# A change to a kernel

A Trainium2 kernel in raw Bass. Each change is traced through the code before it is run; then its result is given, and at the end why.

## The inputs

The reference program's inputs, by name, type and shape:

~~~text
x: float32 [64, 64, 128]
ctx_1024: float32 [64, 64, 128]
mask_BxS2_ik1: int32 [64, 64]
L0_attn_W_qkv: float32 [384, 128]
L0_attn_W_proj: float32 [128, 128]
L0_xattn_Wq: float32 [128, 128]
L0_xattn_bq: float32 [128]
L0_xattn_Wk: float32 [128, 128]
L0_xattn_bk: float32 [128]
L0_xattn_Wv: float32 [128, 128]
L0_xattn_bv: float32 [128]
L0_xattn_Wo: float32 [128, 128]
L0_xattn_bo: float32 [128]
L0_xattn_temperature: float32 [16, 1, 1]
L0_ffn_router_w: float32 [8, 128]
L0_ffn_router_b: float32 [8]
L0_ffn_gate_w: float32 [8, 512, 128]
L0_ffn_up_w: float32 [8, 512, 128]
L0_ffn_down_w: float32 [8, 128, 512]
L1_attn_Wq: float32 [128, 1024]
L1_attn_Wk: float32 [128, 1024]
L1_attn_Wv: float32 [128, 1024]
L1_attn_Wo: float32 [1024, 128]
L1_attn_bo: float32 [128]
L1_ffn_clip_x: float32 [1]
L1_ffn_clip_down: float32 [1]
L1_ffn_w_gate: float32 [352, 128]
L1_ffn_w_up: float32 [352, 128]
L1_ffn_w_down: float32 [128, 352]
~~~

## The kernel

This version passes the check below. Parts that the changes do not touch are left out, as marked.

~~~python
from contextlib import ExitStack
import numpy as np
import concourse.bass as bass
from concourse import mybir
P = 128
B, T, C = 64, 64, 128
NU = B * T // P
H = 16
D0 = C // H
EPS = 1e-5
NEG = -1e30
F32 = mybir.dt.float32
# ... lines 13 to 17 left out
AX = mybir.AxisListType
# ... lines 19 to 34 left out
    for blk in range(n_blocks - 3, n_blocks):
# ... lines 36 to 43 left out
    for blk in range(n_blocks - 3, n_blocks):
        step(blk, blk % 2, prev=True, nxt=n_blocks - 1 - blk)
    epilogue()
def wait_here(eng, sem, value, passed):
    eng.wait_ge(sem, value)
    eng.sem_inc(passed, 1)
def all_statistics(nc, dve, k, stats, mv, var_eps, stats_done, var_ready):
    for reads, write in ((k.X, lambda u: nc.vector.bn_stats(stats[:, u, :], k.X[:, u, :])),
# ... lines 52 to 55 left out
        dve.wait_ge(stats_done, 1 if reads is k.X else 2)
# ... lines 57 to 62 left out
    for blk in range(n_blocks):
# ... lines 64 to 67 left out
    for blk in range(2):
        step(blk, blk % 2, prev=blk > 0, nxt=2)
    with eng.Fori(1, n_blocks // 2 - 1) as i:
        step(i * 2, 0, prev=True, nxt=2)
        step(i * 2 + 1, 1, prev=True, nxt=2)
    for blk in range(n_blocks - 2, n_blocks):
        step(blk, blk % 2, prev=True, nxt=n_blocks - 1 - blk)
    epilogue()
def narrow_attention_phase(nc, k):
    UB = 4
    NB = NU // UB
# ... lines 79 to 85 stand in the diff
    VW = 2 * D0 + 2
    d = k.d
    with ExitStack() as ctx:
        def sb(name, shape, dt=F32):
            return ctx.enter_context(nc.sbuf_tensor(f"n_{name}", shape, dt))
        def ps(name, shape):
            return ctx.enter_context(nc.psum_tensor(f"n_{name}_ps", shape, F32))
        def sem(name):
            return nc.alloc_semaphore(f"n_{name}")
        narrowed = [(dst, sb(f"staged_{name}", list(dst.shape)), name)
                    for dst, name in ((k.causal_keys, "c_causal_keys"), (k.causal_queries, "c_causal_queries"),
                                      (k.identb, "c_ident"), (k.of_batch, "c_of_batch"))]
        wq = [sb(f"wq{i}", [P, C]) for i in range(2)]
        wk = [sb(f"wk{i}", [P, C]) for i in range(2)]
        wv = [sb(f"wv{i}", [P, 2, C // 2]) for i in range(2)]
        wo = [sb(f"wo{i}", [P, C]) for i in range(2)]
        bq = sb("bq", [P, 1])
        bk = sb("bk", [P, 1])
        bv = sb("bv", [P, 1])
        bo = sb("bo", [1, C])
        bias_row = sb("bias_row", [P, C])
# ... lines 107 to 113 stand in the diff
        var_eps = sb("var_eps", [P, UB])
        minus_half = sb("minus_half", [P, UB])
        rstd = sb("rstd", [P, UB])
        xn = sb("xn", [P, UB, C])
# ... lines 118 to 124 stand in the diff
        ET = sb("ET", [P, 2, PAIRS * P])
# ... lines 126 to 132 stand in the diff
        rw = sb("rw", [P, NE])
        stats2 = sb("stats2", [P, UB, 6])
        mv2 = sb("mv2", [P, UB, 2])
        var2_eps = sb("var2_eps", [P, UB])
        rstd2 = sb("rstd2", [P, UB])
        centre2 = sb("centre2", [P, UB])
        xn2 = sb("xn2", [P, 2, UB, C])
        x2T = sb("x2T", [P, TOK])
        stats2_done = sem("stats2_done")
        var2_ready = sem("var2_ready")
        rstd2_ready = sem("rstd2_ready")
# ... lines 144 to 179 left out
        max_done = sem("max_done")
        d_ready = sem("d_ready")
        e_ready = sem("e_ready")
        et_ps = sem("et_ps")
        et_ready = sem("et_ready")
        pv_ps = sem("pv_ps")
        rsum_ready = sem("rsum_ready")
        o_ready = sem("o_ready")
        oT_ps = sem("oT_ps")
        oT_ready = sem("oT_ready")
        y_ps = sem("y_ps")
        x_done = sem("x_done")
# ... lines 192 to 197 stand in the diff
        def rows_of(nb):
            return nb % NB if isinstance(nb, int) else nb
        def run(eng, prologue, step, epilogue):
            prologue()
            step(0, 0, prev=False, nxt=2)
            looped[0] = False
            with eng.Fori(0, NB // 2 - 2) as i:
                step(i * 2 + 1, 1, prev=True, nxt=2)
                step(i * 2 + 2, 0, prev=True, nxt=2)
            for blk in range(NB - 3, ALL):
                step(blk, blk % 2, prev=True, nxt=min(2, ALL - 1 - blk))
            epilogue()
        def run_loops(eng, prologue, step, epilogue):
# ... lines 211 to 222 left out
            for blk in range(ALL - 2, ALL):
                step(blk, blk % 2, prev=True, nxt=ALL - 1 - blk)
            epilogue()
        def later(number, least):
            return not isinstance(number, int) or number >= least
# ... lines 228 to 230 left out
        def _(sp):
            x_blocks = d["x"].rearrange("(u r) t d -> (r t) u d", r=2)
            def load_x(nb):
                sp.dma_start(k.X[:, nb * UB:(nb + 1) * UB, :], x_blocks[:, nb * UB:(nb + 1) * UB, :]).then_inc(x_in[nb], 16)
            def load_ctx(nb):
                sp.dma_start(ctxT[:, nb % 2, :], d["ctxT"][:, (nb - NB) * TOK:(nb - NB + 1) * TOK]).then_inc(ctx_in[nb % 2], 16)
            def keep_rows(nb):
                i = nb - NB
                sp.wait_ge(xn2_ready, i + 1)
                rows = k.xn_rows[i * TOK:(i + 1) * TOK, :].rearrange("(u t) c -> t u c", t=P)
                sp.dma_start(rows, xn2[:, i % 2]).then_inc(kept[i % 2], 16)
# ... lines 242 to 260 left out
            for blk in range(NB, ALL):
                if blk + 2 < ALL:
# ... lines 263 to 266 left out
            for nb in range(ALL - 2, ALL):
# ... lines 268 to 271 left out
        def _(pool):
            def power(nb):
                pool.wait_ge(var_ready, nb + 1)
                nc.gpsimd.tensor_tensor(rstd[:], var_eps[:], minus_half[:], ALU.pow).then_inc(rstd_ready, 1)
            def power2(nb):
                i = nb - NB
                pool.wait_ge(var2_ready, i + 1)
                if i >= 1:
                    pool.wait_ge(xn2_ready, i)
                nc.gpsimd.tensor_tensor(rstd2[:], var2_eps[:], minus_half[:], ALU.pow).then_inc(rstd2_ready, 1)
            def spread_k(nb, p):
                if later(nb, 2):
# ... lines 284 to 290 stand in the diff
                last.then_inc(kx_ready, 1)
            def add_bias(blk):
                if is_cross(blk):
                    if blk == NB:
                        pool.wait_ge(bias_ready, 1)
                    pool.wait_ge(xn_ready, blk + 1)
                    x = k.X[:, bass.ds(rows_of(blk) * UB, UB), :]
                    nc.gpsimd.tensor_tensor(x, x, bias_row[:].unsqueeze(1).broadcast_to([P, UB, C]), ALU.add)\
                        .then_inc(x_biased, 1)
            def prologue():
                nc.gpsimd.memset(minus_half[:], -0.5).then_inc(half_set, 1)
                nc.gpsimd.memset(VB[:], 0.0).then_inc(v_zeroed, 1)
                pool.wait_ge(v_zeroed, 1)
                for r in range(2):
                    one = VB[64 * r:64 * r + 64, :, :, 2 * D0 + r:2 * D0 + r + 1]
# ... lines 306 to 320 left out
            run(pool, prologue, step, lambda: power2(ALL - 1))
        @block.tensor
        def _(pe):
# ... lines 324 to 328 left out
            def project_k(nb, p, rel):
                cross = is_cross(nb)
                pe.wait_ge(xnT_ready, nb + 1)
                if cross:
                    pe.wait_ge(ctx_in[p], (rel // 2 + 1) * 16)
                src = ctxT[:, p, :] if cross else xnT[:]
                nc.tensor.matmul(G_ps[:], wk[cross][:], src, start=True, stop=True).then_inc(k_ps, 1)
# ... lines 336 to 338 left out
            def project_v(nb, p):
                cross = is_cross(nb)
                pe.wait_ge(qT_ready, nb + 1)
                for ub in range(BB):
                    tok = slice(ub * T, (ub + 1) * T)
                    src = ctxT[:, p, tok] if cross else xnT[:, tok]
                    for r in range(2):
                        mm = nc.tensor.matmul(G_ps[64 * r:64 * r + 64, ub * T:(ub + 1) * T], src, wv[cross][:, r, :],
                                              start=True, stop=True)
                mm.then_inc(v_ps, 1)
            def scores(blk, u, p):
                n_ = blk * UB + u
                cross = is_cross(blk)
                if u == 0:
                    pe.wait_ge(kx_ready, blk + 1)
                    if isinstance(blk, int) and blk == 0:
# ... lines 355 to 374 stand in the diff
                pe.wait_ge(e_ready, n_ + 1)
                if later(n_, 1):
                    pe.wait_ge(et_ready, n_)
                for j in range(PAIRS):
                    mm = nc.tensor.transpose(ET_ps[:, j * P:(j + 1) * P], E[:, u % 2, j * P:(j + 1) * P], k.ident[:])
                mm.then_inc(et_ps, 1)
            def weigh_values(blk, u, p):
                n_ = blk * UB + u
                if u == 0:
                    pe.wait_ge(v_ready, blk + 1)
                pe.wait_ge(et_ready, n_ + 1)
# ... lines 386 to 403 left out
            def turn_x2(i, p, bank):
                pe.wait_ge(xn2_ready, i + 1)
                for u in range(UB):
                    mm = nc.tensor.transpose(bank[:, u * P:(u + 1) * P], xn2[:, p, u, :], k.ident[:])
                mm.then_inc(x2T_ps, 1)
            def logits(i, bank):
                pe.wait_ge(x2T_ready, i + 1)
                for u in range(UB):
                    mm = nc.tensor.matmul(bank[:, u * NE:(u + 1) * NE], x2T[:, u * P:(u + 1) * P], rw[:],
                                          start=True, stop=True)
                mm.then_inc(l_ps, 1)
            def bias_product():
# ... lines 416 to 418 left out
                nc.tensor.matmul(PV_ps[:, 0:C], bv[:, 0:1].broadcast_to([P, P]), wo[1][:], start=True, stop=False)
# ... lines 420 to 433 left out
            def step(blk, p, prev, nxt, rel=None):
                if rel is None:
                    rel = blk - NB
                cross = is_cross(blk)
                routed = cross and (not isinstance(blk, int) or blk >= NB + 2)
                for u in range(UB):
# ... lines 440 to 449 left out
                    if isinstance(blk, int) and blk == NB - 2 and u == 1:
                        bias_product()
                    if u == 3 and routed:
                        logits(rel - 2, G_ps)
                    if u == 3 and nxt == 2 and not cross:
# ... lines 455 to 461 left out
                    if u == 2 and routed:
                        pe.wait_ge(x_done, blk)
                        turn_x2(rel - 2, p, G_ps)
                    if u == 3 and nxt == 2 and cross:
                        if routed:
                            pe.wait_ge(l_ready, rel - 1)
                        else:
                            pe.wait_ge(x_done, blk)
                        transpose_x(blk + 2)
                    if isinstance(blk, int) and blk == NB - 2 and u == 1:
                        pe.wait_ge(bias_ready, 1)
                    weigh_values(blk, u, p)
                    if u == 0 and nxt:
                        project_v(blk + 1, 1 - p)
                    if u == 1 and prev:
                        project_o(blk - 1)
# ... lines 478 to 490 stand in the diff
            def evacuate_xT(nb):
                act.wait_ge(xnT_ps, nb + 1)
                if later(nb, 1):
                    act.wait_ge(v_ps, nb)
                nc.scalar.activation(xnT[:], G_ps[:], ACT.Copy).then_inc(xnT_ready, 1)
            def evacuate_k(nb):
                act.wait_ge(k_ps, nb + 1)
                if later(nb, 1):
                    act.wait_ge(kx_ready, nb)
                if is_cross(nb):
# ... lines 501 to 503 left out
            def evacuate_q(nb, p):
# ... lines 505 to 507 left out
                if is_cross(nb):
                    if nb == NB:
                        act.wait_ge(q_tables, 3)
                    nc.scalar.activation(QT[:, p, :], G_ps[:], ACT.Identity, bias=qbias[:, 0:1], scale=qscale[:, 0:1])\
                        .then_inc(qT_ready, 1)
                else:
                    nc.scalar.activation(QT[:, p, :], G_ps[:], ACT.Copy).then_inc(qT_ready, 1)
            def evacuate_v(nb, p):
# ... lines 516 to 518 left out
                for r in range(2):
                    half = slice(64 * r, 64 * r + 64)
                    last = nc.scalar.activation(VB[half, p, :, D0 * r:D0 * (r + 1)],
                                                G_ps[half, :].rearrange("p (g e) -> p g e", e=D0), ACT.Copy)
# ... lines 523 to 528 left out
            def normalise2(nb):
# ... lines 530 to 534 left out
                for u in range(UB):
                    last = nc.scalar.activation(xn2[:, i % 2, u, :], k.X[:, i * UB + u, :], ACT.Identity,
                                                bias=centre2[:, u:u + 1], scale=rstd2[:, u:u + 1])
                last.then_inc(xn2_ready, 1)
            def evacuate_x2T(nb, bank):
                i = nb - NB
                act.wait_ge(x2T_ps, i + 1)
                if i >= 1:
                    act.wait_ge(l_ps, i)
                nc.scalar.activation(x2T[:], bank, ACT.Copy).then_inc(x2T_ready, 1)
            def keep_logits(nb, bank):
                i = nb - NB
                act.wait_ge(l_ps, i + 1)
                nc.scalar.activation(k.LG[:, i * UB:(i + 1) * UB, :], bank[:, 0:UB * NE].rearrange("p (u e) -> p u e", e=NE),
                                     ACT.Copy).then_inc(l_ready, 1)
            def exponentials(blk, u):
                act.wait_ge(d_ready, blk * UB + u + 1)
                nc.scalar.activation(E[:, u % 2, :], E[:, u % 2, :], ACT.Exp,
                                     scale=1.0 if is_cross(blk) else float(D0) ** -0.5).then_inc(e_ready, 1)
# ... lines 554 to 559 left out
            def prologue():
                w = "L0_attn_"
                act.dma_start(k.ident[:], d["c_ident"]).then_inc(ident_in, 16)
                for dst, name in ((wk[0], w + "wkT"), (wq[0], w + "wqT"), (of_head, "c_of_head"), (wv[0], w + "wvT"),
# ... lines 564 to 579 left out
            def step(blk, p, prev, nxt):
                cross = is_cross(blk)
                routed = cross and blk >= NB + 2
                for u in range(UB):
                    if isinstance(blk, int) and blk == NB - 2 and u == 1:
# ... lines 585 to 590 left out
                    if u == 3 and nxt == 2 and not cross:
                        evacuate_xT(blk + 2)
                    if u == 3 and routed:
                        keep_logits(blk - 2, G_ps[:])
                    if u + 1 < UB or nxt:
                        evacuate_e(*ahead(blk, u, p, 1)[:2])
                    if u == 3 and nxt == 2 and cross:
                        evacuate_xT(blk + 2)
                    if u == 2 and routed:
                        evacuate_x2T(blk - 2, G_ps[:])
                    if u + LAG < UB or nxt:
                        exponentials(*ahead(blk, u, p, LAG)[:2])
                    if u == 0 and nxt:
                        evacuate_v(blk + 1, 1 - p)
                    if u == 1 and routed:
                        normalise2(blk - 2)
                    if u == 3 and nxt == 2:
                        evacuate_k(blk + 2)
# ... lines 609 to 620 stand in the diff
            def statistics(nb):
                if isinstance(nb, int) and nb < 2:
                    dve.wait_ge(x_in[nb], 16)
                if is_cross(nb):
                    dve.wait_ge(x_done, nb - (NB - 1))
                for u in range(UB):
                    last = nc.vector.bn_stats(stats[:, u, :], k.X[:, rows_of(nb) * UB + u, :])
                last.then_inc(stats_done, 1)
                wait_here(dve, stats_done, nb * 2 + 1, passed)
                for u in range(UB):
                    last = nc.vector.bn_aggr(mv[:, u, :], stats[:, u, :])
                last.then_inc(stats_done, 1)
                dve.wait_ge(stats_done, nb * 2 + 2)
                nc.vector.tensor_scalar(var_eps[:], mv[:, :, 1], EPS, None, ALU.add).then_inc(var_ready, 1)
            def normalise(nb):
                dve.wait_ge(rstd_ready, nb + 1)
                if later(nb, 1):
                    dve.wait_ge(xnT_ps, nb)
                for u in range(UB):
                    last = nc.vector.tensor_scalar(xn[:, u, :], k.X[:, rows_of(nb) * UB + u, :], mv[:, u, 0:1], rstd[:, u:u + 1],
                                                   ALU.subtract, ALU.mult)
                last.then_inc(xn_ready, 1)
# ... lines 643 to 655 stand in the diff
                dve.wait_ge(pv_ps, n_ + 1)
                pv = PV_ps[:, 0:PAIRS * VW].rearrange("p (j w) -> p j w", w=VW)
                nc.vector.reciprocal(rsum[:].rearrange("p (j r) -> p j r", r=2), pv[:, :, 2 * D0:VW]).then_inc(rsum_ready, 1)
                dve.wait_ge(rsum_ready, n_ + 1)
                if u == 0 and later(blk, 2):
                    dve.wait_ge(oT_ps, blk - 1)
                nc.vector.tensor_tensor(O[:, p, u, :].rearrange("p (j r e) -> p j r e", j=PAIRS, r=2),
                                        pv[:, :, 0:2 * D0].rearrange("p j (r e) -> p j r e", r=2),
                                        rsum[:].rearrange("p (j r) -> p j r", r=2).unsqueeze(3)
                                        .broadcast_to([P, PAIRS, 2, D0]), ALU.mult).then_inc(o_ready, 1)
            def spread_half(nb):
# ... lines 667 to 673 stand in the diff
                i = nb - NB
                dve.wait_ge(x_done, nb + 1)
                for u in range(UB):
                    last = nc.vector.bn_stats(stats2[:, u, :], k.X[:, i * UB + u, :])
                last.then_inc(stats2_done, 1)
                dve.wait_ge(stats2_done, i * 2 + 1)
                for u in range(UB):
                    last = nc.vector.bn_aggr(mv2[:, u, :], stats2[:, u, :])
                last.then_inc(stats2_done, 1)
                dve.wait_ge(stats2_done, i * 2 + 2)
# ... lines 684 to 691 left out
            def add_residual(blk):
# ... lines 693 to 695 left out
                x = k.X[:, bass.ds(rows_of(blk) * UB, UB), :]
                nc.vector.tensor_tensor(x, G_ps[:].rearrange("p (u c) -> p u c", u=UB), x, ALU.add).then_inc(x_done, 1)
            def query_tables():
# ... lines 699 to 701 left out
                nc.vector.tensor_scalar(qscale[:], temp[:], float(D0) ** -0.5, None, ALU.mult).then_inc(q_tables, 1)
# ... lines 703 to 717 left out
            def step(blk, p, prev, nxt):
                cross = is_cross(blk)
                for u in range(UB):
# ... lines 721 to 730 left out
                    if isinstance(blk, int) and blk == NB - 2 and u == 0:
                        query_tables()
                    if cross and u == 0 and blk >= NB + 2:
                        centres2(blk - 2)
                    normalise_o(blk, u, p)
                    if cross and u == 3 and blk >= NB + 1 and nxt:
# ... lines 737 to 739 left out
            def epilogue():
                add_residual(ALL - 1)
                statistics2(ALL - 1)
                centres2(ALL - 1)
# ... lines 744 to 748 left out
    def sb(name, shape, dt=F32):
        return ctx.enter_context(nc.sbuf_tensor(f"m0_{name}", shape, dt))
# ... lines 751 to 773 left out
def plan_phase(nc, k):
# ... lines 775 to 781 left out
    with ExitStack() as ctx:
        def sb(name, shape, dt=F32):
            return ctx.enter_context(nc.sbuf_tensor(f"p_{name}", shape, dt))
        def ps(name):
            return ctx.enter_context(nc.psum_tensor(f"p_{name}_ps", [P, 512], F32))
# ... lines 787 to 812 left out
        token_ps = ps("token")
        place_ps = ps("place")
        count_ps = ps("count")
        expert_ps = ps("expert")
# ... lines 817 to 830 left out
        def _(pe):
# ... lines 832 to 838 left out
            for h in range(2):
                mm = nc.tensor.matmul(place_ps[:, 0:W], unit_count[:, h:h + 1].broadcast_to([P, P]), k.units_ahead[:, h, :],
# ... lines 841 to 863 left out
        def _(dve):
# ... lines 865 to 870 left out
            by_unit = lambda ap: ap.unsqueeze(2).broadcast_to([P, NU, NE])
            by_expert = lambda ap: ap.unsqueeze(1).broadcast_to([P, NU, NE])
# ... lines 873 to 875 left out
            for i, logits in enumerate((LG, rest)):
                chained(nc.vector.tensor_reduce(best[:, i], logits[:], AX.X, ALU.max))
                chained(tt(eq[:], logits[:], by_unit(best[:, i]), ALU.is_equal))
                chained(tt(eq[:], eq[:], by_expert(rank[:]), ALU.mult))
                chained(nc.vector.tensor_reduce(who[:, i], eq[:], AX.X, ALU.max))
# ... lines 881 to 897 left out
            chained(tt(ahead_of[:], tiles_f[:].unsqueeze(1).broadcast_to([P, NE, NE]),
                       k.experts_ahead[:].rearrange("p (e f) -> p e f", f=NE), ALU.mult))
            chained(nc.vector.tensor_reduce(base[:], ahead_of[:], AX.X, ALU.add))
# ... lines 901 to 905 left out
            nc.vector.tensor_reduce(expert_col[:], past[:], AX.X, ALU.add).then_inc(column_ready, 1)
            chained(tt(place[:].rearrange("p (u e) -> p u e", e=NE), place_ps[:, 0:N].rearrange("p (u e) -> p u e", e=NE),
                       by_expert(base_rows[:]), ALU.add))
            chained(tt(picked[:], hot[:], place[:].rearrange("p (u e) -> p u e", e=NE).unsqueeze(1)
                       .broadcast_to([P, 2, NU, NE]), ALU.mult))
            chained(nc.vector.tensor_reduce(slot_f[:], picked[:], AX.X, ALU.add))
# ... lines 912 to 932 left out
def expert_phase(nc, k):
# ... lines 934 to 938 left out
    with ExitStack() as ctx:
        def sb(name, shape, dt=F32):
            return ctx.enter_context(nc.sbuf_tensor(f"e_{name}", shape, dt))
        def ps(name):
            return ctx.enter_context(nc.psum_tensor(f"e_{name}_ps", [P, 512], F32))
# ... lines 944 to 953 left out
        xT_ps = ps("xT")
        G_ps = [ps(f"G{i}") for i in range(2)]
        U_ps = [ps(f"U{i}") for i in range(2)]
        Y_ps = [ps(f"Y{i}") for i in range(2)]
# ... lines 958 to 969 left out
        passed = sem("passed")
        block = ctx.enter_context(nc.Block())
        def later(t, least):
            return not isinstance(t, int) or t >= least
# ... lines 974 to 982 left out
        def _(sp):
            def body(t, j, left):
                p = j % 2
                wait_here(sp, y_ready, t + 1, passed)
# ... lines 987 to 1084 left out
        def _(pool):
            def body(t, j, left):
                wait_here(pool, where_ready, t + 1, passed)
# ... lines 1088 to 1091 left out
def wide_attention_phase(nc, k):
    UB = 2
    NB = NU // UB
    BB = 2 * UB
    TOK = UB * P
    D1 = 64
    G = H // 4
    GH = 4
# ... lines 1100 to 1103 left out
    with ExitStack() as ctx:
        def sb(name, shape, dt=F32):
            return ctx.enter_context(nc.sbuf_tensor(f"{n}_{name}", shape, dt))
        def ps(name, shape):
            return ctx.enter_context(nc.psum_tensor(f"{n}_{name}_ps", shape, F32))
# ... lines 1109 to 1133 left out
        row_max = sb("row_max", [P, 2, GH * UB])
        row_sum = sb("row_sum", [P, 2, GH * UB])
        rsum = sb("rsum", [P, 2, GH * UB])
        E = sb("E", [P, 2, GH * P])
        ET = sb("ET", [P, 2, GH * P])
        OT = sb("OT", [P, 2, UB, 2, P])
        VQ_ps = ps("VQ", [P, 2, 512])
        V_ps = VQ_ps[:, 0, :]
        Q_ps = VQ_ps[:, 1, :]
        KE_ps = ps("KE", [P, 512])
        Y_ps = ps("Y", [P, 512])
        S_ps = ps("S", [P, GH, 512])
# ... lines 1146 to 1169 left out
        d_ready = sem("d_ready")
# ... lines 1171 to 1180 left out
        passed = sem("passed")
# ... lines 1182 to 1185 left out
        def later(number, least):
            return not isinstance(number, int) or number >= least
        def at_most_all(number):
            return min(number, ITEMS) if isinstance(number, int) else number
# ... lines 1190 to 1195 left out
        def _(pool):
# ... lines 1197 to 1201 left out
            def rotate(dst, src):
                nc.gpsimd.tensor_tensor(dst[:, 0, :], src[:, 0, 0, :], src[:, 1, 1, :], ALU.subtract)
                return nc.gpsimd.tensor_tensor(dst[:, 1, :], src[:, 1, 0, :], src[:, 0, 1, :], ALU.add)
# ... lines 1205 to 1216 left out
            def normalise_e(blk, g):
                n_ = blk * G + g
                pool.wait_ge(rsum_ready, n_ + 1)
                e = E[:, g % 2, :].rearrange("p (j t) -> p j t", t=T)
                nc.gpsimd.tensor_tensor(e, e, rsum[:, g % 2, :].unsqueeze(2).broadcast_to([P, GH * UB, T]), ALU.mult)\
                    .then_inc(en_ready, 1)
            def add_bias(blk):
                pool.wait_ge(xn_ready, blk + 1)
                x = k.X[:, bass.ds(blk * UB, UB), :]
                nc.gpsimd.tensor_tensor(x, x, bias_row[:].unsqueeze(1).broadcast_to([P, UB, C]), ALU.add)\
                    .then_inc(x_biased, 1)
            def gather(nb, j, p):
                i, u = j // UB, j % UB
                if j == 0:
                    if later(nb, 2):
                        pool.wait_ge(combined, (nb - 1) * 2)
                    wait_here(pool, where_ready, nb + 1, passed)
# ... lines 1234 to 1269 left out
        def _(pe):
            def transpose_x(nb):
                pe.wait_ge(xn_ready, nb + 1)
                if later(nb, 1):
                    pe.wait_ge(d_ready, nb * G - 2)
                for u in range(UB):
                    mm = nc.tensor.transpose(S_ps[:, 0, u * P:(u + 1) * P], xn[:, u, :], k.ident[:])
# ... lines 1277 to 1307 left out
            def scores(blk, g):
                n_ = blk * G + g
                pe.wait_ge(rq_ready, n_ + 1)
                if later(n_, 1):
                    pe.wait_ge(d_ready, n_)
                if g == 2:
                    pe.wait_ge(xnT_ready, min(blk + 2, NB) if isinstance(blk, int) else blk + 2)
                wait_here(pe, rk_ready, n_ + 1, passed)
                for h in range(GH):
                    half = slice(64 * (h % 2), 64 * (h % 2) + 64)
                    for b in range(2):
                        nc.tensor.matmul(S_ps[64 * b:64 * b + 64, h, 0:P], k.causal_queries[half, 0:T], k.causal_keys[half, 0:P],
                                         start=True, stop=False)
                for a in range(2):
                    for u in range(UB):
                        for b in range(2):
                            tok = slice((2 * b + u) * T, (2 * b + u + 1) * T)
                            for h in range(GH):
                                rows = slice(32 * h, 32 * h + 32)
                                mm = nc.tensor.matmul(S_ps[64 * b:64 * b + 64, h, u * T:(u + 1) * T], RQ[rows, g % 2, a, tok],
                                                      RK[rows, g % 2, a, tok], start=False, stop=(a == 1 and u == UB - 1))
                mm.then_inc(s_ps, 1)
            def transpose_e(blk, g):
# ... lines 1331 to 1333 left out
                for h in range(GH):
                    mm = nc.tensor.transpose(KE_ps[:, h * P:(h + 1) * P], E[:, g % 2, h * P:(h + 1) * P], k.ident[:])
                mm.then_inc(et_ps, 1)
            def weigh_values(blk, g):
# ... lines 1338 to 1340 left out
                wait_here(pe, pq_ready, at_most_all(n_ + 4), passed)
                for j in range(2):
                    for b in range(2):
                        for u in range(UB):
                            rows = slice(64 * u, 64 * u + 64)
                            for r in range(2):
                                h = 2 * j + r
                                mm = nc.tensor.matmul(VQ_ps[64 * r:64 * r + 64, u, j * P + b * T:j * P + (b + 1) * T],
                                                      V[rows, g % 2, b, h * D1:(h + 1) * D1],
                                                      ET[rows, g % 2, h * P + b * T:h * P + (b + 1) * T], start=True, stop=True)
# ... lines 1351 to 1397 left out
        def _(act):
            def normalise(nb):
# ... lines 1400 to 1402 left out
                for u in range(UB):
                    last = nc.scalar.activation(xn[:, u, :], k.X[:, nb * UB + u, :], ACT.Identity,
# ... lines 1405 to 1411 left out
            def evacuate_xT(nb):
# ... lines 1413 to 1416 left out
                nc.scalar.activation(xnT[:].rearrange("c (b u t) -> c u b t", b=2, u=UB),
                                     S_ps[:, 0, 0:TOK].rearrange("c (u b t) -> c u b t", u=UB, b=2), ACT.Copy)\
# ... lines 1419 to 1425 left out
            def exponentials(blk, g):
                act.wait_ge(d_ready, blk * G + g + 1)
                nc.scalar.activation(E[:, g % 2, :], E[:, g % 2, :], ACT.Exp, scale=SCALE).then_inc(e_ready, 1)
# ... lines 1429 to 1475 left out
        def _(dve):
            def combine(nb, i, p):
                if i == 1:
                    wait_here(dve, combined, nb * 2 + 1, passed)
                dve.wait_ge(got[p][i], (nb // 2 + 1) * (16 * UB))
                for u in range(UB):
                    x = k.X[:, nb * UB + u, :]
# ... lines 1483 to 1486 left out
            def statistics(nb):
                wait_here(dve, combined, nb * 2 + 2, passed)
                for u in range(UB):
                    last = nc.vector.bn_stats(stats[:, u, :], k.X[:, nb * UB + u, :])
                last.then_inc(stats_done, 1)
                wait_here(dve, stats_done, nb * 2 + 1, passed)
# ... lines 1493 to 1503 left out
            def products(bank, dst):
                src = bank.rearrange("p (r t) -> p r t", t=T)
                for i, table in enumerate((cos, sin)):
                    last = nc.vector.tensor_tensor(dst[:, i].rearrange("p a (b t) -> p (a b) t", t=T), src,
                                                   table[:].unsqueeze(1).broadcast_to([P, 2 * BB, T]), ALU.mult)
# ... lines 1509 to 1521 left out
            def subtract_max(blk, g):
                n_ = blk * G + g
                dve.wait_ge(s_ps, n_ + 1)
                src = S_ps[:, :, 0:P].rearrange("p h (u t) -> p h u t", t=T)
                top = row_max[:, g % 2, :].rearrange("p (h u) -> p h u", u=UB)
                nc.vector.tensor_reduce(top, src, AX.X, ALU.max).then_inc(max_ready, 1)
# ... lines 1528 to 1530 left out
                nc.vector.tensor_tensor(E[:, g % 2, :].rearrange("p (h u t) -> p h u t", u=UB, t=T), src,
                                        top.unsqueeze(3).broadcast_to([P, GH, UB, T]), ALU.subtract).then_inc(d_ready, 1)
            def reciprocals(blk, g):
                n_ = blk * G + g
                dve.wait_ge(e_ready, n_ + 1)
                nc.vector.tensor_reduce(row_sum[:, g % 2, :], E[:, g % 2, :].rearrange("p (j t) -> p j t", t=T), AX.X, ALU.add)\
# ... lines 1537 to 1541 left out
            def add_residual(blk):
                dve.wait_ge(x_biased, blk + 1)
                dve.wait_ge(y_ps, (blk + 1) * G)
                x = k.X[:, bass.ds(blk * UB, UB), :]
# ... lines 1546 to 1587 left out
def tail_phase(nc, k):
    UB = 4
    NB = NU // UB
    BB = 2 * UB
    TOK = UB * P
    I = k.d["L1_ffn_w_down"].shape[1]
# ... lines 1594 to 1599 left out
    with ExitStack() as ctx:
        def sb(name, shape, dt=F32):
            return ctx.enter_context(nc.sbuf_tensor(f"{n}_{name}", shape, dt))
        def ps(name, shape, dt=F32):
            return ctx.enter_context(nc.psum_tensor(f"{n}_{name}_ps", shape, dt))
# ... lines 1605 to 1607 left out
        ctxK = sb("ctxK", [T, AHEAD, BB, C])
# ... lines 1609 to 1618 left out
        row_max = sb("row_max", [P, 2, UB])
        row_sum = sb("row_sum", [P, UB])
        rsum = sb("rsum", [P, 2, UB])
        E = sb("E", [P, 2, UB, T])
# ... lines 1623 to 1652 left out
        xT_ps = ps("xT", [P, 512])
        S_ps = [ps(f"S{i}", [P, 512]) for i in range(2)]
        ET_ps = ps("ET", [P, 512])
        PV_ps = [ps(f"PV{i}", [P, 512]) for i in range(2)]
        T_ps = [ps(f"T{i}", [P, 1024], BF16) for i in range(2)]
        G_ps = S_ps
# ... lines 1659 to 1673 left out
        max_done = sem("max_done")
        d_ready = sem("d_ready")
# ... lines 1676 to 1721 left out
        def units(blk):
            return slice(blk * UB, (blk + 1) * UB)
        @block.sync
        def _(sp):
            def load_ctx(nb):
# ... lines 1727 to 1730 left out
                sp.dma_start(ctxK[:, p, :, :], d["ctxK"][:, nb * BB:(nb + 1) * BB, :]).then_inc(ctx_in[p], 16)
# ... lines 1732 to 1747 left out
        def _(pool):
# ... lines 1749 to 1753 left out
            def normalise_e(nb):
                pool.wait_ge(rsum_ready, nb + 1)
                e = E[:, nb % 2]
                nc.gpsimd.tensor_tensor(e, e, rsum[:, nb % 2, :].unsqueeze(2).broadcast_to([P, UB, T]), ALU.mult)\
# ... lines 1758 to 1800 left out
        def _(pe):
# ... lines 1802 to 1808 left out
            def scores(nb):
                p = nb % 2
                bank = S_ps[p]
                if nb >= 2:
                    pe.wait_ge(d_ready, nb - 1)
                nc.tensor.matmul(bank[:, 0:UB * T], k.causal_queries[0:T, :], k.causal_keys[0:T, 0:UB * T],
                                 start=True, stop=False)
                nc.tensor.matmul(bank[:, 0:UB * T], k.of_batch[:], pad[:, nb * UB * T:(nb + 1) * UB * T],
# ... lines 1817 to 1819 left out
                for b in range(BB):
                    half = slice(64 * (b % 2), 64 * (b % 2) + 64)
                    mm = nc.tensor.matmul(bank[half, (b // 2) * T:(b // 2 + 1) * T], xnT[:, p, b * T:(b + 1) * T],
                                          ctxT[:, nb % AHEAD, b * T:(b + 1) * T], start=False, stop=(b >= BB - 2))
                mm.then_inc(s_ps, 1)
            def transpose_e(blk):
# ... lines 1826 to 1828 left out
                for u in range(UB):
                    mm = nc.tensor.transpose(ET_ps[0:T, u * P:(u + 1) * P], E[:, blk % 2, u, :], k.ident[:])
                mm.then_inc(et_ps, 1)
            def weigh_values(blk):
# ... lines 1833 to 1835 left out
                for b in range(BB):
                    half = slice(64 * (b % 2), 64 * (b % 2) + 64)
# ... lines 1838 to 1905 left out
            nc.tensor.matmul(D_ps[0][:, 0:C], out_scale[:, 0:1].broadcast_to([P, P]), k.ident[:], start=True, stop=True)\
# ... lines 1907 to 1911 left out
        def _(act):
            def normalise(s, nb):
# ... lines 1914 to 1916 left out
                for u in range(UB):
                    dst = XN[:, nb * UB + u, :] if s else xn[:, nb % 2, u, :]
                    last = nc.scalar.activation(dst, k.X[:, nb * UB + u, :], ACT.Identity, bias=centre[s][:, u:u + 1],
# ... lines 1920 to 1926 left out
            def exponentials(nb):
                act.wait_ge(d_ready, nb + 1)
                nc.scalar.activation(E[:, nb % 2], E[:, nb % 2], ACT.Exp, scale=float(C) ** -0.5).then_inc(e_ready, 1)
# ... lines 1930 to 2014 left out
        def _(dve):
            def statistics(s, nb):
                if s:
                    dve.wait_ge(x_done, nb + 1)
                for u in range(UB):
                    last = nc.vector.bn_stats(stats[s][:, u, :], k.X[:, nb * UB + u, :])
# ... lines 2021 to 2033 left out
            def subtract_max(nb):
                p = nb % 2
                dve.wait_ge(s_ps, nb + 1)
                src = S_ps[p][:, 0:UB * T].rearrange("p (u t) -> p u t", t=T)
                nc.vector.tensor_reduce(row_max[:, p, :], src, AX.X, ALU.max).then_inc(max_done, 1)
                dve.wait_ge(max_done, nb + 1)
                if nb >= 2:
                    dve.wait_ge(et_ps, nb - 1)
                nc.vector.tensor_tensor(E[:, p], src, row_max[:, p, :].unsqueeze(2).broadcast_to([P, UB, T]), ALU.subtract)\
                    .then_inc(d_ready, 1)
            def sums(nb):
                p = nb % 2
                dve.wait_ge(e_ready, nb + 1)
                nc.vector.tensor_reduce(row_sum[:], E[:, p], AX.X, ALU.add).then_inc(sum_done, 1)
# ... lines 2048 to 2051 left out
            def add_residual(blk):
                dve.wait_ge(pv_ps, blk + 1)
                x = k.X[:, units(blk), :]
                nc.vector.tensor_tensor(x, PV_ps[blk % 2][:].rearrange("p (u c) -> p u c", u=UB), x, ALU.add).then_inc(x_done, 1)
            def magnitude_x(nb):
                dve.wait_ge(XN_ready, nb + 1)
                nc.vector.tensor_reduce(x_max[:, nb:nb + 1], XN[:, units(nb), :].rearrange("p u c -> p (u c)"),
                                        AX.X, ALU.max, apply_absolute_value=True).then_inc(xmax_done, 1)
            def weight_scales():
                dve.wait_ge(setup, 4)
                dve.wait_ge(w_in, 16 * N_WEIGHTS)
                for g in range(2):
                    nc.vector.tensor_reduce(w_max[:, g * NC:(g + 1) * NC], w_rows[g][:], AX.X, ALU.max, apply_absolute_value=True)
                nc.vector.tensor_reduce(w_max[:, 2 * NC:2 * NC + 1], w_down[:], AX.X, ALU.max, apply_absolute_value=True)\
# ... lines 2066 to 2075 left out
            def find_scale(i, maxima):
                nc.vector.tensor_reduce(all_max[:, 2 * i:2 * i + 1], maxima[:], AX.X, ALU.max).then_inc(local_max, 1)
                dve.wait_ge(max_row, i + 1)
                nc.vector.tensor_reduce(all_max[0:1, 2 * i + 1:2 * i + 2], xT_ps[0:1, 2 * P:3 * P], AX.X, ALU.max)\
# ... lines 2080 to 2096 left out
            def hidden(blk):
                def chunk(c):
                    return HT[0:ROWS[c], c, blk * TOK:(blk + 1) * TOK]
                def magnitude(c):
                    n_ = blk * NC + c
                    dve.wait_ge(h_done, n_ + 1)
                    nc.vector.tensor_reduce(h_max[0:ROWS[c], n_:n_ + 1], chunk(c), AX.X, ALU.max,
# ... lines 2104 to 2122 left out
            def output(blk):
                p = blk % 2
                dve.wait_ge(d_ps, blk + 1)
                nc.vector.tensor_tensor(D_ps[p][:].rearrange("p (u c) -> p u c", c=C), D_ps[p][:].rearrange("p (u c) -> p u c", c=C),
                                        out_row[:].unsqueeze(1).broadcast_to([P, UB, C]), ALU.mult).then_inc(y_scaled, 1)
# ... lines 2128 to 2130 left out
                nc.vector.tensor_tensor(y[:, p, :].rearrange("p (u c) -> p u c", c=C),
                                        D_ps[p][:].rearrange("p (u c) -> p u c", c=C), k.X[:, units(blk), :], ALU.add)\
                    .then_inc(y_ready, 1)
            def quantise_rows(g):
# ... lines 2135 to 2137 left out
                nc.vector.tensor_tensor(w_t[:].rearrange("p (c n) -> p c n", n=C), w_rows[g][:],
                                        w_inv[:, g * NC:(g + 1) * NC].unsqueeze(2).broadcast_to([P, NC, C]), ALU.mult)\
# ... lines 2140 to 2218 left out
def decoder_kernel(nc, dram, out):
# ... lines 2220 to 2222 left out
    with ExitStack() as ctx:
        def sb(name, shape, dt=F32):
            return ctx.enter_context(nc.sbuf_tensor(name, shape, dt))
        k.X = sb("X", [P, NU, C])
        k.ident = sb("ident", [P, P])
        k.ones_row = sb("ones_row", [1, 512])
        k.causal_queries = sb("causal_queries", [P, P], BF16)
        k.causal_keys = sb("causal_keys", [P, 512], BF16)
# ... lines 2231 to 2234 left out
        k.xn_rows = nc.dram_tensor("xn_rows", (NU * P, C), F32, kind="Internal").ap()
# ... lines 2236 to 2243 left out
def constants():
    t = np.arange(T)
    inv_freq = np.float32(1.0) / np.float32(10000.0) ** (np.arange(0, 64, 2, dtype=np.float32) / np.float32(64))
    angle = inv_freq[:, None] * t.astype(np.float32)[None, :]
    return {
        "c_ident": np.eye(P, dtype=np.float32),
        "c_upper": np.triu(np.ones((P, P), np.float16), 1),
        "c_units_ahead": np.concatenate([np.triu(np.ones((NU, NU)), 1)[:, None, :, None] * np.eye(8)[None, :, None, :]
                                         * np.ones((NU, 8, NU, 8)), np.ones((NU, 1, 1, 1)) * np.eye(8)[None, :, None, :]], 2)
        .reshape(2, P, NU * 8 + 8).transpose(1, 0, 2).astype(np.float16),
        "c_one_column": np.ones((P, 1), np.float16),
        "c_rank": np.tile(8.0 - np.arange(8, dtype=np.float32), (P, 1)),
        "c_experts_ahead": np.tile(np.tril(np.ones((8, 8), np.float32), -1).reshape(1, 64), (P, 1)),
        "c_part_no": np.arange(P, dtype=np.float32)[:, None],
        "c_tile_no": np.tile(np.arange(2 * NU + 8), (P, 1)).astype(np.float16),
        "c_row_no": np.tile(np.arange(P), (P, 1)).astype(np.float16),
        "c_token_no": (np.arange(NU)[None, None, :] * P + np.arange(P)[:, None, None] - NU * P // 2).astype(np.float32),
        "c_of_batch": (np.arange(P)[None, :] // T == np.arange(2)[:, None]).astype(np.float32),
        "c_ones_row": np.ones((1, 512), np.float32),
        "c_causal_queries": np.tile(np.eye(T), (2, 2)).astype(np.float32),
# ... lines 2264 to 2270 stand in the diff
    f = {"x": a["x"], "ctxT": a["ctx_1024"].reshape(B * T, C).T,
         "ctxK": a["ctx_1024"].transpose(1, 0, 2), "mask": a["mask_BxS2_ik1"].reshape(NU, 2, T).transpose(1, 0, 2).reshape(2, NU * T)}
    for n in ("w_gate", "w_up", "w_down"):
        f[f"L1_ffn_{n}"] = a[f"L1_ffn_{n}"]
    f["L1_ffn_clips"] = np.broadcast_to(np.stack([a["L1_ffn_clip_x"], a["L1_ffn_clip_down"]], 1), (P, 2))
    qkv = a["L0_attn_W_qkv"]
    for i, n in enumerate("qkv"):
        f[f"L0_attn_w{n}T"] = qkv[i * C:(i + 1) * C].T
        f[f"L0_xattn_w{n}T"] = a[f"L0_xattn_W{n}"].T
    for n in ("L0_attn_wvT", "L0_xattn_wvT"):
        f[n] = f[n].reshape(C, H // 2, 2, D0).transpose(0, 2, 1, 3).reshape(C, 2, C // 2)
# ... lines 2282 to 2286 left out
    f["L0_xattn_temp"] = np.repeat(a["L0_xattn_temperature"].reshape(H), D0).reshape(C, 1)
    f["L0_ffn_router_w"] = a["L0_ffn_router_w"].T
    f["L0_ffn_router_b"] = np.tile(a["L0_ffn_router_b"].reshape(1, 8), (P, 1))
# ... lines 2290 to 2296 left out
    f["L1_attn_bo"] = np.tile(a["L1_attn_bo"].reshape(1, C), (P, 1))
    return f
def kernel(**inputs):
# ... lines 2300 to 2303 left out
    for name, a in {**laid_out(inputs), **constants()}.items():
        a = np.ascontiguousarray(a)
# ... lines 2306 to 2311 left out
~~~

## The check

Each version is built for the chip and then run in the instruction-level simulator with its race detector on. The run must end, and the outputs must be finite and agree with the reference within bounds. A version can fail by a data race, a semaphore race, a deadlock, NaN or inf, wrong values, a read of memory that it has not written, or a refusal by the build. The simulator fills memory that was never written with NaN and refuses most reads of bytes that still belong to an earlier tile.

## Change 1, to the kernel above

~~~diff
--- before.py
+++ after.py
@@ -79,7 +79,7 @@
     ALL = 2 * NB
     BB = 2 * UB
     TOK = UB * P
-    HALF = H // 2
+    QUARTER = H // 4
     PAIRS = H // 2
     LAG = 2
     NE = 8
@@ -107,7 +107,7 @@
         temp = sb("temp", [P, 1])
         qscale = sb("qscale", [P, 1])
         qbias = sb("qbias", [P, 1])
-        of_head = sb("of_head", [P, HALF])
+        of_head = sb("of_head", [P, QUARTER])
         ctxT = sb("ctxT", [P, 2, TOK])
         stats = sb("stats", [P, UB, 6])
         mv = sb("mv", [P, UB, 2])
@@ -118,7 +118,7 @@
         xnT = sb("xnT", [P, TOK])
         QT = sb("QT", [P, 2, TOK])
         KT = sb("KT", [P, TOK])
-        KX = sb("KX", [P, 2, BB, HALF * T])
+        KX = sb("KX", [P, 2, BB, QUARTER * T])
         VB = sb("VB", [P, 2, BB * PAIRS, VW])
         row_max = sb("row_max", [P, 2, H])
         E = sb("E", [P, 2, H * T])
@@ -126,7 +126,7 @@
         rsum = sb("rsum", [P, H])
         O = sb("O", [P, 2, UB, C])
         OT = sb("OT", [P, TOK])
-        S_ps = [ps(f"S{i}", [P, 2, 512]) for i in range(2)]
+        S_ps = ps("S", [P, 4, 512])
         ET_ps = ps("ET", [P, PAIRS * P])
         PV_ps = ps("PV", [P, 512])
         G_ps = ps("G", [P, 512])
@@ -192,6 +192,8 @@
         passed = sem("passed")
         N_WEIGHTS = (5, 10)
         block = ctx.enter_context(nc.Block())
+        def last_bank(q):
+            return S_ps[:, q]
         looped = [False]
         def is_cross(nb):
             return nb >= NB if isinstance(nb, int) else looped[0]
@@ -284,7 +286,7 @@
                     pool.wait_ge(s_ps, (nb - 1) * UB)
                 wait_here(pool, kT_ready, nb + 1, passed)
                 src = KT[:].rearrange("c (b t) -> c b t", t=T)
-                heads = range(HALF // 2) if isinstance(nb, int) and nb == 0 else range(HALF)
+                heads = range(QUARTER // 2) if isinstance(nb, int) and nb == 0 else range(QUARTER)
                 for h in heads:
                     last = nc.gpsimd.tensor_scalar(KX[:, p, :, h * T:(h + 1) * T], src, of_head[:, h:h + 1], 1.0,
                                                    ALU.mult, ALU.mult)
@@ -355,20 +357,20 @@
                         pe.wait_ge(causal_ready, 2)
                         pe.wait_ge(kx_halved, 1)
                     pe.wait_ge(qT_ready, blk + 1)
-                if later(blk, 1) or u >= 2:
-                    wait_here(pe, d_ready, n_ - 1, passed)
-                bank = S_ps[u % 2]
-                rows = [slice(64 * r, 64 * r + 64) for r in range(2)]
+                if later(n_, 1):
+                    wait_here(pe, d_ready, n_, passed)
+                halves = [slice(64 * r, 64 * r + 64) for r in range(2)]
                 if not cross:
-                    for b in range(2):
-                        for r in range(2):
-                            nc.tensor.matmul(bank[rows[b], r, :], k.causal_queries[rows[r], 0:T], k.causal_keys[rows[r], :],
-                                             start=True, stop=False)
+                    for q in range(4):
+                        for b in range(2):
+                            nc.tensor.matmul(S_ps[halves[b], q, 0:QUARTER * T], k.causal_queries[halves[q % 2], 0:T],
+                                             k.causal_keys[halves[q % 2], 0:QUARTER * T], start=True, stop=False)
                 for b in range(2):
-                    for r in range(2):
+                    for q in range(4):
                         at = 2 * u + b
-                        mm = nc.tensor.matmul(bank[rows[b], r, :], QT[rows[r], p, at * T:(at + 1) * T],
-                                              KX[rows[r], p, at, :], start=cross, stop=True)
+                        heads = slice(32 * q, 32 * q + 32)
+                        mm = nc.tensor.matmul(S_ps[halves[b], q, 0:QUARTER * T], QT[heads, p, at * T:(at + 1) * T],
+                                              KX[heads, p, at, :], start=cross, stop=True)
                 mm.then_inc(s_ps, 1)
             def transpose_e(blk, u):
                 n_ = blk * UB + u
@@ -478,13 +480,13 @@
                     if u == 3 and nxt == 2:
                         project_k(blk + 2, p, rel + 2)
             def epilogue():
-                turn_x2(NB - 2, 0, S_ps[0][:, 0, :])
+                turn_x2(NB - 2, 0, last_bank(0))
                 pe.wait_ge(l_ready, NB - 2)
                 turn_o(ALL - 1, 1)
-                logits(NB - 2, S_ps[0][:, 1, :])
+                logits(NB - 2, last_bank(1))
                 project_o(ALL - 1)
-                turn_x2(NB - 1, 1, S_ps[1][:, 0, :])
-                logits(NB - 1, S_ps[1][:, 1, :])
+                turn_x2(NB - 1, 1, last_bank(2))
+                logits(NB - 1, last_bank(3))
             run_loops(pe, prologue, step, epilogue)
         @block.scalar
         def _(act):
@@ -609,12 +611,12 @@
                     if u == 3 and not nxt:
                         normalise2(blk - 1)
             def epilogue():
-                evacuate_x2T(ALL - 2, S_ps[0][:, 0, :])
+                evacuate_x2T(ALL - 2, last_bank(0))
                 evacuate_oT(ALL - 1)
-                keep_logits(ALL - 2, S_ps[0][:, 1, :])
+                keep_logits(ALL - 2, last_bank(1))
                 normalise2(ALL - 1)
-                evacuate_x2T(ALL - 1, S_ps[1][:, 0, :])
-                keep_logits(ALL - 1, S_ps[1][:, 1, :])
+                evacuate_x2T(ALL - 1, last_bank(2))
+                keep_logits(ALL - 1, last_bank(3))
             run(act, prologue, step, epilogue)
         @block.vector
         def _(dve):
@@ -643,13 +645,14 @@
             def subtract_max(blk, u):
                 n_ = blk * UB + u
                 dve.wait_ge(s_ps, n_ + 1)
-                src = S_ps[u % 2][:].rearrange("p r (j t) -> p (r j) t", t=T)
-                nc.vector.tensor_reduce(row_max[:, u % 2, :], src, AX.X, ALU.max).then_inc(max_done, 1)
+                src = S_ps[:, :, 0:QUARTER * T].rearrange("p q (j t) -> p q j t", t=T)
+                nc.vector.tensor_reduce(row_max[:, u % 2, :].rearrange("p (q j) -> p q j", q=4), src, AX.X, ALU.max).then_inc(max_done, 1)
                 dve.wait_ge(max_done, n_ + 1)
                 if later(blk, 1) or u >= 2:
                     dve.wait_ge(et_ps, n_ - 1)
-                nc.vector.tensor_tensor(E[:, u % 2, :].rearrange("p (j t) -> p j t", t=T), src,
-                                        row_max[:, u % 2, :].unsqueeze(2).broadcast_to([P, H, T]),
+                nc.vector.tensor_tensor(E[:, u % 2, :].rearrange("p (q j t) -> p q j t", q=4, t=T), src,
+                                        row_max[:, u % 2, :].rearrange("p (q j) -> p q j", q=4).unsqueeze(3)
+                                        .broadcast_to([P, 4, QUARTER, T]),
                                         ALU.subtract).then_inc(d_ready, 1)
             def normalise_o(blk, u, p):
                 n_ = blk * UB + u
@@ -667,7 +670,7 @@
                 dve.wait_ge(kT_ready, 1)
                 dve.wait_ge(weights[0], 16 * N_WEIGHTS[0])
                 src = KT[:].rearrange("c (b t) -> c b t", t=T)
-                for h in range(HALF // 2, HALF):
+                for h in range(QUARTER // 2, QUARTER):
                     last = nc.vector.tensor_scalar(KX[:, 0, :, h * T:(h + 1) * T], src, of_head[:, h:h + 1], None, ALU.mult)
                 last.then_inc(kx_halved, 1)
             def statistics2(nb):
@@ -2264,7 +2267,7 @@
         "c_causal_keys": np.tile(np.where(t[None, :] > t[:, None], NEG, 0.0), (2, 8)).astype(np.float32),
         "c_cos": np.tile(np.cos(angle), (4, 1)).astype(np.float32),
         "c_sin": np.tile(np.sin(angle), (4, 1)).astype(np.float32),
-        "c_of_head": (np.arange(P)[:, None] % 64 // D0 == np.arange(H // 2)[None, :]).astype(np.float32),
+        "c_of_head": (np.arange(P)[:, None] % 32 // D0 == np.arange(H // 4)[None, :]).astype(np.float32),
     }
 def laid_out(inputs):
     a = {name: np.asarray(v) for name, v in inputs.items()}
~~~

### Trace

**Step 1. Hunks in order.**
- Constants: `HALF` (8) becomes `QUARTER` (4).
- `of_head` becomes [128, 4].
- `KX` becomes [P, 2, 8, 256].
- `S_ps` goes from two tensors of two banks to one [P, 4, 512] tensor.
- `last_bank(q)` returns `S_ps[:, q]`.
- `spread_k` runs 2 heads for block 0, otherwise 4.
- `scores` waits for `d_ready` at `n_`, writes four banks, and uses 32-row operands.
- The tensor and scalar epilogues use `last_bank(0..3)`.
- `subtract_max` reads a 4-bank view.
- `spread_half` covers heads 2 and 3.
- `c_of_head` becomes `% 32 // D0` against 4 columns.

**Step 2. Space and names.** PSUM: S takes 4 banks, ET takes 8*128 fp32 = 2 banks, PV 1 and G 1, so 8 as before. `KX` drops from 32 KiB to 16 KiB per partition. No printed line still names `HALF`. The left-out lines cannot be inspected for it.

**Step 3. Is every byte of KX written, and with the right head?** Block 0: the pool writes h = 0, 1 and `spread_half` writes h = 2, 3, giving columns 0:128 and 128:256. They are disjoint, and the tensor engine waits for both (`kx_ready`, `kx_halved`). Later blocks: the pool writes h = 0..3. The DMA source of `of_head` is [128, 4], which matches the tile. Channel c = 77: 77 % 32 = 13, 13 // 8 = 1, so it is live in column block 1. Its head is 77 // 8 = 9 = 4*2 + 1, quarter 2, j = 1. The matmul uses rows 64:96 for q = 2, so bank 2, columns 64:128 hold head 9. That is correct.

**Step 4. Shapes of the matmuls.** Stationary `QT[heads, p, at*T:(at+1)*T]` is 32 x 64; moving `KX[heads, p, at, :]` is 32 x 256; the output is 64 partitions x 256 columns at partition 0 or 64. Row starts 0, 32, 64, 96 are legal tile positions, and both operands start at the same partition. 256 fp32 stay inside one 2 KiB bank. The mask matmul has K = 64, M = 64, N = 256. `causal_keys[..., 0:256]` is four copies of the 64 x 64 mask, one per head, and the eye in `causal_queries` routes row t to query t.

**Step 5. Do the written-bits survive?** For self attention, bank q, half b receives exactly one `start=True` mask matmul, which clears that bank over two quadrants. One score matmul with `start=False` follows on the same 256 columns and adds. The mask for b = 1 clears quadrants 2 and 3 only, leaving b = 0 alone, as the Trainium skill's "PSUM — Partial Sum Buffer" gives the zero region. For cross attention each score has `start=True` and is the only write to its region. No group is cut.

**Step 6. Can different row tiles meet in one bank?** The same page warns that two row tiles writing one bank x quadrant collide. Among scores, row tile q always goes to bank q, so neighbours differ in bank. The mask and score of one bank may differ in rows: bank 1 is masked from rows 64:128 and scored from rows 32:64; bank 2 is masked from rows 0:64 and scored from rows 64:96.
Issue order is mask q0b0, q0b1, q1b0, q1b1, q2b0, q2b1, q3b0, q3b1, then score b0q0, b0q1, and so on. Mask q3b0 reuses the array tile of mask q1b0, so it streams after it, and score b0q1 starts no earlier than q3b0, since starts are in program order. For bank 2, score b0q0 needs the array rows 0:32 used by mask q2b0, and score b0q2 starts after it. The b = 1 half is the same. Banks 0 and 3 keep overlapping rows. Likely no two row tiles write one bank x quadrant at once.

**Step 7. Is S free when overwritten?** There is now a single buffer. Unit 0 writes without a wait. Unit 1 waits for `d_ready` >= 1, raised by the subtract of unit 0, its last reader, which itself follows `max_done`. Unit 63 waits for 63, unit 127 for 127. In the loop `later` is true for a non-int, so the wait is always emitted. The old condition skipped u = 0, 1 of block 0; the new one skips only n_ = 0. `s_ps` = n_ + 1 still gates the reader.

**Step 8. Does the tighter wait close a cycle?** `scores(m)` now needs `subtract_max(m-1)`, which needs `et_ps` >= m-2, meaning the transpose of unit m-3. The place of `scores` in the tensor step is left out. The scalar step evacuates E one unit ahead and exponentiates `LAG` = 2 ahead, so the transpose runs one ahead.
- If scores run 2 ahead at step n: subtract of n+1, transpose of n-1, issued at step n-2. Satisfied.
- If they ran 3 ahead: subtract of n+2, transpose of n, issued at step n-1. Still satisfied, provided vector subtracts n+2 before `normalise_o` of n, which its 2-ahead consumers suggest.

For the first trips, subtracts of units 0 and 1 have no `et_ps` wait, so `scores` 1 and 2 can be met. Of the vector queue's other waits, `pv_ps` of n-1 and `y_ps` from u == 1 come from tensor instructions of earlier steps. No cycle appears, but hidden placement leaves some doubt.

**Step 9. Vector operands.** `src` is [P, 4, 4, 64] with steps 512, 64, 1: partition plus three free dims. `tensor_reduce` over X gives [P, 4, 4], matching `row_max[:, u % 2, :]` split with q = 4. The subtract has one PSUM input and one SBUF input; the output `E` split (q j t) is 4*4*64 = 1024. Flat head order is 4q + j, as the P·V stage expects. Columns 256:512 of each bank are never read here, so no unwritten byte enters. `row_max` slots are reused two units later, behind `s_ps`, which now sits behind `d_ready`.

**Step 10. KX reuse.** `spread_k(nb)` waits for `s_ps` >= (nb-1)*UB, so block nb-2's scores are complete before its slot is rewritten. For nb = 2 that is 4: units 0..3. It holds.

**Step 11. Epilogue.** `turn_x2(NB - 2, 0, last_bank(0))` writes bank 0, which the last unit's subtract now reads, where formerly `S_ps[0]` ended one unit earlier. The last block's `transpose_e` waits for `e_ready` at the last number, whose exponential waited for `d_ready` of that unit, so the read is over. The epilogue's four uses of S go to banks 0, 1, 2 and 3: always distinct. `logits` waits for `x2T_ready`, and the evacuations wait for `x2T_ps` and `l_ps`. `logits` writes 32 columns, and `keep_logits` reads those same 32. `S_ps[:, q]` is a [P, 512] view, equal to the old argument shape.

**Step 12. Weighing.** The layout, mask, constants and ordering agree. The riskiest new access is the tensor engine overwriting all four banks each unit; `wait_here(pe, d_ready, n_, passed)` closes it. Residual risks are the hidden issue positions (a deadlock) and hidden uses of the old name. The forecast is a pass.

Verdict before the run: it passes the check (chance of passing: 86 in 100).

### Result

The version passed the check. It also gave the right result on a Trainium2 chip.

## Why change 1 passed

A near version failed with a data race:

~~~text
PsumBankConflict: PSUM bank conflict (core 0): DVE READ(n_S_ps) and the earlier PE WRITE(n_S_ps) both use PSUM bank 0, partitions 0-31, and nothing orders them: the earlier instruction is PE instruction #39 and engine DVE is only synchronized with PE instructions through #38.
Prior Instruction I-365 :  PE Matmult out=[dt.float32@n_S_ps_set+256:[[2048, 64], [1, 256]]] in=[dt.bfloat16@causal_keys_set:[[512, 64], [1, 256]], dt.bfloat16@causal_queries_set:[[128, 64], [1, 64]]] start_tensor_calc=True stop_tensor_calc=False tile_size=(64, 64) tile_position=(0, 0) 
[cut]
~~~

From that version to this one (the hunks that bear on the fault; one other is left out):

~~~diff
--- before.py
+++ after.py
@@ -127,5 +127,5 @@
         O = sb("O", [P, 2, UB, C])
         OT = sb("OT", [P, TOK])
-        S_ps = ps("S", [P, 4, 2, QUARTER * T])
+        S_ps = ps("S", [P, 4, 512])
         ET_ps = ps("ET", [P, PAIRS * P])
         PV_ps = ps("PV", [P, 512])
@@ -358,11 +358,11 @@
                         pe.wait_ge(kx_halved, 1)
                     pe.wait_ge(qT_ready, blk + 1)
-                if later(blk, 1) or u >= 2:
-                    wait_here(pe, d_ready, n_ - 1, passed)
+                if later(n_, 1):
+                    wait_here(pe, d_ready, n_, passed)
                 halves = [slice(64 * r, 64 * r + 64) for r in range(2)]
                 if not cross:
                     for q in range(4):
                         for b in range(2):
-                            nc.tensor.matmul(S_ps[halves[b], q, u % 2, :], k.causal_queries[halves[q % 2], 0:T],
+                            nc.tensor.matmul(S_ps[halves[b], q, 0:QUARTER * T], k.causal_queries[halves[q % 2], 0:T],
                                              k.causal_keys[halves[q % 2], 0:QUARTER * T], start=True, stop=False)
                 for b in range(2):
@@ -370,5 +370,5 @@
                         at = 2 * u + b
                         heads = slice(32 * q, 32 * q + 32)
-                        mm = nc.tensor.matmul(S_ps[halves[b], q, u % 2, :], QT[heads, p, at * T:(at + 1) * T],
+                        mm = nc.tensor.matmul(S_ps[halves[b], q, 0:QUARTER * T], QT[heads, p, at * T:(at + 1) * T],
                                               KX[heads, p, at, :], start=cross, stop=True)
                 mm.then_inc(s_ps, 1)
@@ -646,5 +646,5 @@
                 n_ = blk * UB + u
                 dve.wait_ge(s_ps, n_ + 1)
-                src = S_ps[:, :, u % 2, :].rearrange("p q (j t) -> p q j t", t=T)
+                src = S_ps[:, :, 0:QUARTER * T].rearrange("p q (j t) -> p q j t", t=T)
                 nc.vector.tensor_reduce(row_max[:, u % 2, :].rearrange("p (q j) -> p q j", q=4), src, AX.X, ALU.max).then_inc(max_done, 1)
                 dve.wait_ge(max_done, n_ + 1)
~~~

The easiest break was the hand-over of `S_ps` between consecutive units. The kernel before the change gave even and odd units separate two-bank tensors. Now every unit writes columns 0:256 of all four banks, so unit n+1 may not start while DVE still reads unit n. `wait_here(pe, d_ready, n_, passed)` under `if later(n_, 1):` holds it. `d_ready` comes from the subtract, the last DVE reader, which follows the reduction through `max_done`.

The near version declared `[P, 4, 2, QUARTER * T]` and put each parity in one half of every bank, but waited only for `n_ - 1` and skipped units 0 and 1. The message's PE write sits at offset 256 with row step 2048: q = 0, `u % 2` = 1, the mask matmul of an odd unit, likely unit 1. It meets a DVE read of bank 0, likely the even unit's reduction in columns 0:256. The columns are disjoint but the bank is not, and DVE is synchronized only through PE #38. The rule is in the message and in the PSUM page: order engines by bank and quadrant, not by address. In that layout the wait for n_ was missing; in this one it is also needed because the bytes themselves are reused. This layout with the old wait was not run.

The trace in hindsight. Step 7 decided it: one buffer, and PE waits for the previous unit's last reader. Its "unit 127 for 127" is false: `NU` is 32, `NB` is 8 and `ALL` is 16, so there are 64 units and the last, 63, waits for 63. The conclusion stands. Step 8 rested on left-out queue positions and guessed how far scores run ahead; the pass settles that the tighter wait causes no deadlock. It also settles step 2's doubt about hidden uses of `HALF`. The chip's right result agrees with step 6's conclusion for that run.

To carry over. When PSUM double buffering is repacked so that consecutive units share banks, check that the writer waits for the previous unit's last reader on another engine, even where the columns are disjoint.
